# A change to a kernel

A Trainium2 kernel in raw Bass. Each change is traced through the code before it is run; then its result is given, and at the end why.

## The inputs

From the reference program:

~~~python
kernel_name = 'mk_gnn_preln_d4_gnn_r8_4d7754'
~~~

The reference program's inputs, by name, type and shape:

~~~text
x: float32 [12500, 64]
src: int32 [212500]
dst: int32 [212500]
edge_type_65: int32 [212500]
edge_weight: float32 [212500]
edge_weight1: float32 [212500, 1]
node_vec1: float32 [12500, 1]
L0_gnn_kernel: float32 [64, 64]
L0_gnn_bias: float32 [64]
L1_gnn_W: float32 [64, 64]
L1_gnn_b: float32 [64]
L1_gnn_w1: float32 [130, 64]
L1_gnn_b1: float32 [64]
L1_gnn_w2: float32 [64, 64]
L1_gnn_b2: float32 [64]
L1_gnn_w3: float32 [64, 1]
L1_gnn_b3: float32 [1]
L1_gnn_gamma: float32 [64]
L1_gnn_beta: float32 [64]
L2_gnn_W1: float32 [64, 64]
L2_gnn_a_src1: float32 [8, 8]
L2_gnn_a_dst1: float32 [8, 8]
L2_gnn_b1: float32 [64]
L2_gnn_W2: float32 [64, 64]
L2_gnn_a_src2: float32 [8, 8]
L2_gnn_a_dst2: float32 [8, 8]
L2_gnn_b2: float32 [64]
L2_gnn_W3: float32 [64, 64]
L2_gnn_a_src3: float32 [8, 8]
L2_gnn_a_dst3: float32 [8, 8]
L2_gnn_b3: float32 [64]
L3_gnn_W: float32 [2, 65, 64, 64]
L3_gnn_root: float32 [2, 64, 64]
L3_gnn_bias: float32 [2, 64]
L3_gnn_res_W: float32 [2, 64, 64]
L3_gnn_res_b: float32 [2, 64]
~~~

## The kernel

This version passes the check below. Parts that the changes do not touch are left out, as marked.

~~~python
from contextlib import ExitStack
import concourse.bass as bass
from concourse import mybir
F32, I32, BF16 = mybir.dt.float32, mybir.dt.int32, mybir.dt.bfloat16
ALU, ACT, AX = mybir.AluOpType, mybir.ActivationFunctionType, mybir.AxisListType
ENG = mybir.EngineType
ds = bass.ds
P = 128
N, E, D = 12500, 212500, 64
H = 8
R = 65
RT = R + 2
K = 8
CE = K * P
ET = 1664
EB = ET // P
EP = ET * P
CHUNKS = ET // K
NT = 100
NR = NT * P
G = 4
NB = 98
BT = 1768
BCHUNKS = BT // K
RW = 72
NW = 8
KA = 5
CLEARS = 48
ZERO = BT * RW // CLEARS
# ... lines 30 to 39 left out
class Chain:
    def __init__(self, eng, sem, base=0):
        self.eng, self.sem, self.base, self.n = eng, sem, base, 0
    def __call__(self, ins):
        self.n += 1
        ins.then_inc(self.sem, 1)
        self.eng.wait_ge(self.sem, self.base + self.n)
# ... lines 47 to 65 left out
def skewed(eng, first, second, count=CHUNKS):
    first(0, 0, 0)
    last = (count - 1) // 2
    with eng.Fori(0, last) as i:
        first(i * 2 + 1, 1, i)
        second(i * 2, 0, i)
        first(i * 2 + 2, 0, i + 1)
        second(i * 2 + 1, 1, i)
    if count % 2 == 0:
        first(count - 1, 1, last)
# ... lines 76 to 79 left out
def rounds(eng, steps, count=CHUNKS):
    def turn(t, i, q):
        for step, lead in steps:
            if not isinstance(t, int) or 0 <= t + lead < count:
                step(t + lead, (q + lead) % 4, i + (q + lead) // 4)
    for t in range(-max(lead for _, lead in steps), 0):
        turn(t, t // 4, t % 4)
    full = (count - max(lead for _, lead in steps)) // 4
    with eng.Fori(0, full) as i:
        for q in range(4):
            turn(i * 4 + q, i, q)
    for t in range(4 * full, count):
        turn(t, t // 4, t % 4)
def bases(nc, engine, base, c, first=0, count=K, top=N, per=K):
    _, regs = nc.values_load_multi_w_load_instructions(
        base[0:1, ds(c * per + first, count)], engines=(engine,), min_val=0, max_val=top,
# ... lines 96 to 101 left out
class Phase:
# ... lines 103 to 112 left out
    def sem(self, name):
        self.used.append(self.nc.alloc_semaphore(f"{self.name}_{name}"))
        return self.used[-1]
    def sems(self, names):
        return [self.sem(n) for n in names.split()]
    def sb(self, name, shape, dt=F32):
        return self.stack.enter_context(self.nc.sbuf_tensor(f"{self.name}_{name}", shape, dt))
    def ps(self, name, shape, dt=F32):
        return self.stack.enter_context(self.nc.psum_tensor(f"{self.name}_{name}", shape, dt))
def floor_by(chain, v, out, x, n):
# ... lines 123 to 136 stand in the diff
        rel16, in16 = (g.node[:, :, :].rearrange("p t d -> p (t d)")[:, n * EB * P // 2:(n + 1) * EB * P // 2].bitcast(
            BF16).rearrange("p (g e) -> p g e", e=P) for n in range(2))
        first_tile = ph.sb("first_tile", [P, EB, 1])
        dstf = g.sort[:, DST, :]
        turn = [ph.ps(f"turn{n}", [P, 512]) for n in range(4)]
        src_r, dst_r, prev_r, next_r, type_r = range(5)
        flat = EP - E
        with nc.Block() as block:
            @block.gpsimd
            def _(pool):
                nc.gpsimd.iota(g.iota[:, :], [[1, P]], base=0, channel_multiplier=0,
                               allow_small_or_imprecise_dtypes=True).then_inc(const, 1)
                nc.gpsimd.iota(g.lane[:, 0:1], [[0, 1]], base=0, channel_multiplier=1,
                               allow_small_or_imprecise_dtypes=True).then_inc(const, 1)
                nc.gpsimd.memset(g.ident[:, :], 0.0).then_inc(const, 1)
                nc.gpsimd.memset(g.upper[:, :], 1.0).then_inc(const, 1)
                nc.gpsimd.memset(g.heads[:, :], 1.0).then_inc(const, 1)
                pool.wait_ge(const, 5)
                nc.gpsimd.affine_select(out=g.ident[:, :], in_=g.ident[:, :], compare_op=ALU.not_equal,
                                        fill=1.0, base=0, pattern=[[-1, P]], channel_multiplier=1).then_inc(const, 1)
                nc.gpsimd.affine_select(out=g.upper[:, :], in_=g.upper[:, :], compare_op=ALU.is_gt,
                                        fill=0.0, base=0, pattern=[[1, P]], channel_multiplier=-1).then_inc(const, 1)
                hv = g.heads[:, 0:D].rearrange("p (h c) -> p h c", h=H)
                nc.gpsimd.affine_select(out=hv, in_=hv, compare_op=ALU.is_equal, fill=0.0, base=0,
                                        pattern=[[-1, H], [0, D // H]], channel_multiplier=1).then_inc(const, 1)
                iv = g.heads[:, D:D + 2 * H].rearrange("p (a h) -> p a h", a=2)
                nc.gpsimd.affine_select(out=iv, in_=iv, compare_op=ALU.is_equal, fill=0.0, base=0,
                                        pattern=[[0, 2], [-1, H]], channel_multiplier=1).then_inc(const, 1)
                pool.wait_ge(const, 9)
# ... lines 166 to 171 stand in the diff
                             (g.ew_p, g.ew), (g.ew1_p, g.ew1.rearrange("e o -> (e o)"))):
                    sp.dma_start(d[16:16 + E].rearrange("(a b) -> a b", a=20), a.rearrange("(a b) -> a b", a=20)
                                 ).then_inc(loaded, 16)
                sp.wait_ge(padded, 5)
                for d, p in ((g.src_p, 0), (g.dst_p, 0), (g.type_p, 1)):
                    sp.dma_start(d[16 + E:16 + EP].rearrange("(a b) -> a b", b=4), padi[0:flat // 4, 4 * p:4 * p + 4]
                                 ).then_inc(loaded, 16)
                for d in (g.ew_p, g.ew1_p):
                    sp.dma_start(d[16 + E:16 + EP].rearrange("(a b) -> a b", b=4), padf[0:flat // 4, 0:4]
                                 ).then_inc(loaded, 16)
                for at in (0, 16 + EP):
                    sp.dma_start(g.dst_p[at:at + 16].rearrange("(a b) -> a b", a=4), padi[0:4, 8:12]).then_inc(loaded, 16)
                sp.wait_ge(loaded, 12 * 16)
                for n, (d, off) in enumerate(((g.src_p, 16), (g.dst_p, 16), (g.dst_p, 15), (g.dst_p, 17),
# ... lines 186 to 203 stand in the diff
                nc.vector.memset(padi[:, 0:4], N).then_inc(padded, 1)
# ... lines 205 to 210 stand in the diff
                dve.wait_ge(rows_in, 7 * 16)
                for n in range(5):
                    chain(nc.vector.tensor_copy(rows[n][:, :, :], raw[n][:, :, :]))
                chain(nc.vector.tensor_tensor(rel16[:, :, :], rows[dst_r][:], rows[dst_r][:, :, 0:1].broadcast_to([P, EB, P]),
                                              ALU.subtract))
                chain(nc.vector.tensor_tensor(begins[:, :, :], rows[dst_r][:], rows[prev_r][:], ALU.not_equal))
                chain(nc.vector.tensor_tensor(rows[next_r][:], rows[dst_r][:], rows[next_r][:], ALU.not_equal))
                chain(nc.vector.tensor_scalar(mask[:, 1], rows[next_r][:], -BIG, None, ALU.mult))
                floor_by(chain, nc.vector, first_tile[:, :, :], rows[dst_r][:, :, 0:1], P)
                chain(nc.vector.tensor_scalar(first_tile[:, :, :], first_tile[:, :, :], float(P), None, ALU.mult))
                chain(nc.vector.tensor_tensor(in16[:, :, :], rows[dst_r][:], first_tile[:, :, :].broadcast_to([P, EB, P]),
                                              ALU.subtract))
                nc.vector.tensor_scalar(mask[:, 0], begins[:, :, :], -BIG, None, ALU.mult).then_inc(stored, 1)
                bank = 0
                for t, field in ((g.edges, SRC), (g.sort, DST), (g.edges, TYPE), (g.sort, EW), (g.sort, EW1),
                                 (g.edges, END)):
                    for b in range(0, EB, 4):
                        w = min(4, EB - b) * P
                        o = t[:, field, b * P:b * P + w]
                        dve.wait_ge(turned, bank + 1)
                        nc.vector.tensor_copy(o, turn[bank % 2][:, 0:w]).then_inc(copied, 1)
                        bank += 1
                dve.wait_ge(copied, bank)
                nc.vector.tensor_copy(g.base[0:1, :], dstf[0:1, :]).then_inc(copied, 1)
                for n, o in enumerate(range(0, ET, 512)):
                    w = min(512, ET - o)
                    dve.wait_ge(turned, bank + 1 + n)
                    nc.vector.tensor_tensor(g.edges[:, REL, o:o + w], dstf[:, o:o + w], turn[2 + n % 2][:, 0:w],
                                            ALU.subtract).then_inc(copied, 1)
                dve.wait_ge(copied, bank + 5)
# ... lines 241 to 244 left out
            def _(pe):
                pe.wait_ge(const, 9)
                pe.wait_ge(step, 8)
                bank = 0
                for src in (rows[src_r], rows[dst_r], rows[type_r], raw[5], raw[6], rows[next_r]):
                    for b in range(0, EB, 4):
                        if bank >= 2:
                            pe.wait_ge(copied, bank - 1)
                        for k in range(b, min(b + 4, EB)):
# ... lines 254 to 257 left out
                pe.wait_ge(copied, bank)
                pe.wait_ge(padded, 1)
                for n, o in enumerate(range(0, ET, 512)):
                    w = min(512, ET - o)
                    if n >= 2:
                        pe.wait_ge(copied, bank + 1 + n - 1)
                    nc.tensor.matmul(turn[2 + n % 2][:, 0:w], g.ones[0:1, :], dstf[0:1, o:o + w], start=True,
                                     stop=True).then_inc(turned, 1)
def power(nc, g, act, asked, given, n, data):
    act.wait_ge(asked, n)
    nc.scalar.activation(g.root[:, 0, :], data, ACT.Ln).then_inc(given, 1)
    act.wait_ge(given, 2 * n - 1)
    nc.scalar.activation(g.root[:, 0, :], g.root[:, 0, :], ACT.Exp, scale=-0.5).then_inc(given, 1)
def ask_power(nc, g, dve, chain, asked, given, n, data, exponent):
    dve.sem_inc(asked, 1)
    dve.wait_ge(given, 2 * n)
# ... lines 274 to 282 left out
def layernorm_relu(nc, g, dve, chain, x, h, sq, stat, asked, given, n=1):
# ... lines 284 to 287 left out
    chain(v.tensor_tensor(sq[:, :, :], h, h, ALU.mult))
    chain(v.tensor_reduce(stat[:, 1, :], sq[:, :, :], AX.X, ALU.add))
    chain(v.tensor_scalar(stat[:, 1, :], stat[:, 1, :], 1.0 / D, 1e-5, ALU.mult, ALU.add))
    ask_power(nc, g, dve, chain, asked, given, n, stat[:, 1, :], -0.5)
    chain(v.tensor_tensor(h, h, spread(stat[:, 1, :], D), ALU.mult))
    chain(v.tensor_scalar(h, h, 0.0, None, ALU.max))
def nodes_view(t, cols=slice(0, D)):
# ... lines 295 to 316 stand in the diff
            def _(act):
                power(nc, g, act, asked, given, 1, stat[:, 1, :])
def project(nc, g, name, weights, stores, first=None, dots=None, split=None, split_cols=slice(D + H, D + 2 * H),
            keep=None):
    cols = len(weights) * D
    extra = 2 * H if dots else 0
    groups = NT // G
    with Phase(nc, name) as ph:
        (w_in, staged, turned, turned_c, hidden, hidden_c, made, made_c, dotted) = ph.sems(
            "w_in staged turned turned_c hidden hidden_c made made_c dotted")
        step, mark, mark_a = ph.sems("step mark mark_a")
        put = [ph.sem(f"put{s}") for s in range(2)]
        puts = len(stores) + (split is not None)
        wide = split_cols.stop - split_cols.start
        parts, rest = ph.sb("parts", [P, 2, G, 3, wide], BF16), ph.sb("rest", [P, G, wide])
# ... lines 332 to 342 left out
        loads = sum(m is not None for m in weights) + (2 if first else 0) + (2 if dots else 0)
        with nc.Block() as block:
            @block.sync
            def _(sp):
# ... lines 347 to 350 left out
                if first:
                    sp.dma_start(w1[:, :], first[0]).then_inc(w_in, 16)
                    sp.dma_start(b1[:, :], first[1].unsqueeze(1)).then_inc(w_in, 16)
# ... lines 354 to 387 left out
            def _(dve):
# ... lines 389 to 392 left out
                def head(t, s, i):
                    dve.wait_ge(turned, ready(t))
                    dve.wait_ge(hidden if first else made, free2(t))
                    nc.vector.tensor_copy(ft[:, s, :], psf[s][:, :]).then_inc(turned_c, 1)
                def tail(t, s, i):
# ... lines 398 to 408 left out
                    if splits:
# ... lines 410 to 416 left out
                        chain(nc.vector.tensor_copy(p2, rest[:, :, :]))
# ... lines 418 to 420 left out
            def _(pe):
# ... lines 422 to 430 left out
                def tail(t, s, i):
# ... lines 432 to 434 left out
                    if first:
# ... lines 436 to 452 left out
def prime(eng, ph, g, sems):
    spot = ph.sb("prime", [1, len(sems), 16])
    for n, sem in enumerate(sems):
        eng.dma_start(spot[0:1, n, :], g.w["L0_gnn_bias"][16 * n:16 * n + 16].unsqueeze(0)).then_inc(sem, 16)
def bucket_places(nc, g):
    with Phase(nc, "hist") as ph:
        split, counted, kept, mark_a = ph.sems("split counted kept mark_a")
        step, asked, told, turned, taken, numbered, stored = ph.sems("step asked told turned taken numbered stored")
# ... lines 461 to 463 left out
        hi, first = ph.sb("hi", [1, BT]), ph.sb("first", [1, BCHUNKS])
        tile_no, begun = ph.sb("tile_no", [NB, BT]), ph.sb("begun", [NB, BT], BF16)
        place, rest = ph.sb("place", [P, EB, NB]), ph.sb("rest", [P, EB, NB])
        parts = ph.sb("parts", [P, 3, EB, NB], BF16)
        ps_n = [ph.ps(f"n{s}", [P, 512]) for s in range(2)]
        ps_h = [ph.ps(f"h{s}", [P, 512]) for s in range(2)]
        ps_t = [ph.ps(f"t{s}", [P, 512]) for s in range(4)]
        pieces = [(n, o, min(512, BT - o)) for n, o in enumerate(range(0, BT, 512))]
        groups = [(n, 4 * n, min(4, EB - 4 * n)) for n in range((EB + 3) // 4)]
        with nc.Block() as block:
            @block.gpsimd
# ... lines 475 to 480 stand in the diff
                def body(c, s, i):
                    dve.wait_ge(counted, free2(c))
                    nc.vector.tensor_tensor(one[:, s], repeat(g.iota[:, 0:NB], K),
                                            spread(g.sort[:, HI, ds(c * K, K)], NB), ALU.is_equal).then_inc(split, 1)
                pairs(dve, body)
            @block.tensor
            def _(pe):
                pe.sem_inc(counted, START)
                def body(c, s, i):
                    pe.wait_ge(split, ready(c))
                    pe.wait_ge(kept, free2(c))
                    for k in range(K):
                        last = nc.tensor.matmul(ps_n[s][0:NB, k:k + 1], one[:, s, k, :], g.ones16[:, 0:1], start=True,
                                                stop=True)
                    last.then_inc(counted, 1)
                pairs(pe, body)
            @block.scalar
            def _(act):
                act.sem_inc(kept, START)
                def body(c, s, i):
                    act.wait_ge(counted, ready(c))
                    alone(act, mark_a)
                    nc.scalar.activation(cnt[:, ds(c * K, K)], ps_n[s][0:NB, 0:K], ACT.Copy).then_inc(kept, 1)
                pairs(act, body)
        with nc.Block() as block:
            @block.vector
            def _(dve):
                v = nc.vector
                chain = Chain(dve, step)
# ... lines 510 to 514 left out
                dve.sem_inc(asked, 1)
# ... lines 516 to 522 left out
                dve.sem_inc(asked, 1)
# ... lines 524 to 527 left out
                chain(v.tensor_tensor(rest[:, :, :], place[:, :, :], parts[:, 0], ALU.subtract))
                chain(v.tensor_copy(parts[:, 1], rest[:, :, :]))
                chain(v.tensor_tensor(rest[:, :, :], rest[:, :, :], parts[:, 1], ALU.subtract))
                chain(v.tensor_copy(parts[:, 2], rest[:, :, :]))
# ... lines 532 to 542 left out
            def _(pe):
                pe.wait_ge(asked, 1)
                nc.tensor.matmul(ps_n[0][0:NB, 0:1], g.upper[0:NB, 0:NB], col[:, 0:1], start=True, stop=True).then_inc(told, 1)
                pe.wait_ge(asked, 2)
# ... lines 547 to 557 left out
            def _(sp):
                sp.wait_ge(taken, 1)
                for a in range(3):
                    sp.dma_start(g.place_rows[a, :].rearrange("(j p b) -> p j b", p=P, b=NB), parts[:, a]).then_inc(stored, 16)
                sp.wait_ge(stored, 48)
def edges_ordered(nc, g):
    with Phase(nc, "order") as ph:
        (turned, looked, weighed, filled, members, counted, count_c, split, ranked, placed) = ph.sems(
            "turned looked weighed filled members counted count_c split ranked placed")
        step_c, step_p, opened, cleared, inverted, kept, mark_a = ph.sems(
            "step_c step_p opened cleared inverted kept mark_a")
        rel_in, win, landed = ([ph.sem(f"{n}{q}") for q in range(4)] for n in ("rel_in", "win", "landed"))
# ... lines 570 to 592 left out
        with nc.Block() as block:
# ... lines 594 to 600 left out
                    sp.dma_start(place[:, s, :], g.place_rows[:, ds(c * (K * NB), K * NB)]).then_inc(win[q], 16)
                    for k, b in enumerate(bases(nc, ENG.SP, g.base, c)):
                        sp.dma_start(table[:, s, k, :], g.gcn_table16[ds(b, P), :]).then_inc(win[q], 16)
                rounds(sp, [(load, 0)])
                sp.dma_start(g.edges_kept, g.edges[:, :, :].rearrange("p f t -> p (f t)")).then_inc(kept, 16)
                sp.dma_start(g.base_kept, g.base[:, :]).then_inc(kept, 16)
                sp.wait_ge(kept, 32)
            @block.gpsimd
            def _(pool):
                prime(pool, ph, g, landed)
                pool.wait_ge(g.zeroed, 16 * CLEARS)
                def send(c, q, i):
                    pool.wait_ge(filled, ready(c))
                    pool.wait_ge(placed, ready(c))
                    pool.sem_inc(opened, 1)
                    for k in range(K):
                        nc.gpsimd.indirect_dma_start(g.bucket[:, :],
                                                     bass.IndirectOffsetOnAxis(ap=index[:, q, k:k + 1], axis=0),
                                                     rec[:, q, k, :], None).then_inc(landed[q], 16)
                rounds(pool, [(send, 0)])
# ... lines 621 to 623 left out
            def _(act):
                for q in (weighed, filled):
                    act.sem_inc(q, START)
                act.wait_ge(cleared, 3)
# ... lines 628 to 642 left out
            def _(dve):
# ... lines 644 to 646 left out
                v.memset(counts[:, :], 0.0).then_inc(cleared, 1)
                v.memset(rec[:, :, :, :], 0.0).then_inc(cleared, 1)
                v.tensor_copy(iota, g.iota[:, :]).then_inc(cleared, 1)
                dve.wait_ge(cleared, 3)
# ... lines 651 to 669 left out
                def add(k):
                    def step(c, q, i):
# ... lines 672 to 759 left out
            def _(dve):
                chain = Chain(dve, inverted)
                chain(nc.vector.tensor_scalar(g.node[:, :, 0:R], g.node[:, :, 0:R], 1.0, None, ALU.max))
                chain(nc.vector.reciprocal(g.node[:, :, 0:R], g.node[:, :, 0:R]))
            @block.sync
            def _(sp):
                sp.wait_ge(inverted, 2)
                sp.dma_start(nodes_view(g.inv_count, slice(0, R)), g.node[:, :, 0:R]).then_inc(kept, 16)
                sp.wait_ge(kept, 48)
def sum_gcn(nc, g):
    with Phase(nc, "gsum") as ph:
        members, apart, drawn, rest0, part2, summed, added, sorted_c, cleared, turned, copied, stored = ph.sems(
            "members apart drawn rest0 part2 summed added sorted_c cleared turned copied stored")
        mark_a, mark_p = ph.sems("mark_a mark_p")
        rec_in = [ph.sem(f"rec_in{q}") for q in range(4)]
# ... lines 775 to 777 left out
        rest, last_part = ph.sb("rest", [P, 2, K, D]), ph.sb("last_part", [P, 2, K, D], BF16)
# ... lines 779 to 781 left out
        rows = g.bucket.rearrange("(n p k) f -> n p (k f)", p=P, k=K)
# ... lines 783 to 788 left out
        with nc.Block() as block:
            @block.sync
            def _(sp):
                def load(c, q, i):
                    sp.wait_ge(summed, free4(c))
                    sp.wait_ge(sorted_c, free4(c))
                    sp.dma_start(rec[:, q].rearrange("p k f -> p (k f)"),
                                 rows[ds(c, 1), :, :].rearrange("o p f -> (o p) f")).then_inc(rec_in[q], 16)
                rounds(sp, [(load, 0)], BCHUNKS)
# ... lines 798 to 819 left out
            def _(dve):
# ... lines 821 to 823 left out
                v.memset(zeros[:, :], 0.0).then_inc(cleared, 1)
                v.memset(g.sums[:, :, :], 0.0).then_inc(cleared, 1)
                dve.wait_ge(cleared, 2)
# ... lines 827 to 848 left out
            def _(pe):
                pe.sem_inc(summed, START)
                pe.wait_ge(cleared, 1)
# ... lines 852 to 868 left out
        with nc.Block() as block:
            @block.tensor
            def _(pe):
                for n, o, w in tiles:
                    if n >= 2:
                        pe.wait_ge(copied, n - 1)
                    nc.tensor.transpose(ps_lo[n % 2][0:w, 0:P], g.sorted[:, 2, o:o + w], g.ident[:, :]).then_inc(turned, 1)
            @block.scalar
            def _(act):
                for n, o, w in tiles:
                    act.wait_ge(turned, n + 1)
                    nc.scalar.activation(lo16[0:w, n, :], ps_lo[n % 2][0:w, 0:P], ACT.Copy).then_inc(copied, 1)
            @block.sync
            def _(sp):
                full = BT // P
                sp.wait_ge(copied, len(tiles))
                sp.dma_start(g.lo_rows[0:full * P * P].rearrange("(n p e) -> p n e", p=P, e=P), lo16[:, 0:full, :]
                             ).then_inc(stored, 16)
                sp.dma_start(g.lo_rows[full * P * P:BT * P].rearrange("(p e) -> p e", e=P), lo16[0:BT - full * P, full, :]
                             ).then_inc(stored, 16)
                sp.wait_ge(stored, 32)
def after_gcn(nc, g):
    with Phase(nc, "gcn_end") as ph:
        loaded, step, stored, done, asked, given = ph.sems("loaded step stored done asked given")
        x, total, stat = ph.sb("x", [P, NT, D]), g.sums, ph.sb("stat", [P, 2, NT])
        bias = ph.sb("bias", [P, D])
        with nc.Block() as block:
            @block.sync
            def _(sp):
                sp.dma_start(x[:, :, :], nodes_view(g.xs)).then_inc(loaded, 16)
                sp.dma_start(bias[:, :], g.w["L0_gnn_bias"].partition_broadcast(P)).then_inc(loaded, 16)
                sp.wait_ge(done, 1)
                sp.dma_start(nodes_view(g.xs), x[:, :, :]).then_inc(stored, 16)
                sp.wait_ge(stored, 16)
            @block.vector
            def _(dve):
                chain = Chain(dve, step)
                dve.wait_ge(loaded, 32)
                chain(nc.vector.tensor_tensor(total[:, :, :], total[:, :, :], repeat(bias[:, :], NT), ALU.add))
                chain(nc.vector.tensor_scalar(total[:, :, :], total[:, :, :], 0.0, None, ALU.max))
                chain(nc.vector.tensor_tensor(x[:, :, :], x[:, :, :], total[:, :, :], ALU.add))
                dve.sem_inc(done, 1)
                layernorm_relu(nc, g, dve, chain, x, g.node[:, :, 0:D], total, stat, asked, given)
            @block.scalar
            def _(act):
                power(nc, g, act, asked, given, 1, stat[:, 1, :])
# ... lines 915 to 918 left out
def hyperbolic_in(nc, g):
    with Phase(nc, "log") as ph:
        step, ready_x, stored, asked, given, logs = ph.sems("step ready_x stored asked given logs")
        sq, rest, stat = ph.sb("sq", [P, NT, D]), g.sums, ph.sb("stat", [P, 5, NT])
        x = g.node
        d, t, q, yn = (stat[:, n, :] for n in range(4))
        with nc.Block() as block:
            @block.sync
            def _(sp):
                sp.wait_ge(ready_x, 1)
                sp.dma_start(nodes_view(g.hyp_dst), sq[:, :, :]).then_inc(stored, 16)
                sp.wait_ge(stored, 16)
            @block.scalar
            def _(act):
                power(nc, g, act, asked, given, 1, q)
                act.wait_ge(ready_x, 2)
                nc.scalar.activation(d, t, ACT.Ln, bias=1.0).then_inc(logs, 1)
                power(nc, g, act, asked, given, 2, yn)
# ... lines 937 to 965 left out
def edges_hyperbolic(nc, g):
    w = g.w
    with Phase(nc, "hyp") as ph:
        (staged, gather_at, turned, looked, squared, rooted, argued, geo, joined, h_kept, flat, flat_c, members) = ph.sems(
# ... lines 970 to 988 left out
        part, rest = ph.sb("part", [P, 2, K, D]), ph.sb("rest", [P, 2, K, D])
# ... lines 990 to 1006 left out
        with nc.Block() as block:
# ... lines 1008 to 1025 left out
            def _(pool):
                def gather(c, q, i):
                    pool.wait_ge(joined, free4(c))
                    pool.wait_ge(h_kept, free4(c))
                    pool.wait_ge(gather_at, ready(c))
                    pool.sem_inc(opened, 1)
                    for k in range(K):
                        nc.gpsimd.indirect_dma_start(
                            from_dst[:, q, k, :], None, g.hyp_dst[:, :],
                            bass.IndirectOffsetOnAxis(ap=src_at[:, q, k:k + 1], axis=0)).then_inc(got[q], 16)
                rounds(pool, [(gather, 0)], BCHUNKS)
# ... lines 1037 to 1092 left out
            def _(dve):
# ... lines 1094 to 1181 left out
                def first_rest(c, q, i):
                    dve.wait_ge(weighted, ready(c))
                    whole = flat_of(part[:, q % 2])
                    v.tensor_tensor(flat_of(rest[:, q % 2]), whole, upper(whole), ALU.subtract).then_inc(rest0, 1)
                def third_part(c, q, i):
                    dve.wait_ge(rest0, ready(c))
                    whole = flat_of(rest[:, q % 2])
                    v.tensor_tensor(flat_of(last_part[:, q % 2]), whole, upper(whole), ALU.subtract).then_inc(part2, 1)
                def pair_d1(c, q, i):
                    dve.wait_ge(geo, ready(c))
                    whole = pair[:, q, 0:2, :].rearrange("p a r -> p (a r)")
# ... lines 1193 to 1208 left out
            def _(pe):
# ... lines 1210 to 1215 left out
                def look(c, q, i):
# ... lines 1217 to 1220 left out
                    for k in range(K):
                        own = g.here[:, ds(regs[k], 1), :, :].rearrange("p o a d -> p (o a) d")
# ... lines 1223 to 1274 left out
def columns_to_nodes(nc, g, outer, sums, rows, ps):
    with Phase(nc, outer.name + "_turn") as ph:
        turned, copied = ph.sems("turned copied")
        with nc.Block() as block:
            @block.tensor
            def _(pe):
                for t in range(NT // G):
                    if t >= 2:
                        pe.wait_ge(copied, t - 1)
                    for j in range(G):
                        at = (t * G + j) * P
                        last = nc.tensor.transpose(ps[t % 2][:, j * rows:(j + 1) * rows], sums[0:rows, at:at + P],
                                                   g.ident[0:rows, 0:rows])
                    last.then_inc(turned, 1)
            @block.vector
            def _(dve):
                for t in range(NT // G):
                    dve.wait_ge(turned, t + 1)
                    nc.vector.tensor_copy(g.node[:, t * G:(t + 1) * G, 0:rows],
                                          ps[t % 2][:, 0:G * rows].rearrange("p (j r) -> p j r", j=G)).then_inc(copied, 1)
def after_hyperbolic(nc, g):
    with Phase(nc, "hyp_end") as ph:
        loaded, step, stored, done, asked, given, acted = ph.sems("loaded step stored done asked given acted")
        x, y, stat = ph.sb("x", [P, NT, D]), g.sums, ph.sb("stat", [P, 4, NT])
# ... lines 1299 to 1304 left out
            def _(sp):
                sp.dma_start(x[:, :, :], nodes_view(g.xs)).then_inc(loaded, 16)
                sp.dma_start(h, nodes_view(g.hyp_dst, slice(2 * D, 3 * D))).then_inc(loaded, 16)
                sp.dma_start(gamma[:, :], g.w["L1_gnn_gamma"].partition_broadcast(P)).then_inc(loaded, 16)
                sp.dma_start(beta[:, :], g.w["L1_gnn_beta"].partition_broadcast(P)).then_inc(loaded, 16)
                sp.wait_ge(done, 4)
                sp.dma_start(nodes_view(g.xs), x[:, :, :]).then_inc(stored, 16)
                sp.wait_ge(stored, 16)
            @block.scalar
            def _(act):
                power(nc, g, act, asked, given, 1, stat[:, 1, :])
                power(nc, g, act, asked, given, 2, stat[:, 2, :])
                act.wait_ge(done, 2)
                nc.scalar.activation(stat[:, 3, :], stat[:, 2, :], ACT.Tanh, scale=0.5).then_inc(acted, 1)
                act.wait_ge(done, 3)
                nc.scalar.activation(y[:, :, :], y[:, :, :], ACT.Silu).then_inc(acted, 1)
                power(nc, g, act, asked, given, 3, stat[:, 1, :])
# ... lines 1322 to 1361 left out
def edges_attention(nc, g, name):
    with Phase(nc, name) as ph:
# ... lines 1364 to 1367 left out
        step_a, step_b, step_c, opened, cleared, mark_a, mark_p, far_off, far = ph.sems(
# ... lines 1369 to 1371 left out
        rows = D + 2 * H
# ... lines 1373 to 1393 left out
        with nc.Block() as block:
# ... lines 1395 to 1410 left out
            def _(pool):
                def gather(c, q, i):
                    pool.wait_ge(filled, free4(c))
                    pool.wait_ge(gather_at, ready(c))
                    pool.sem_inc(opened, 1)
                    for k in range(K):
                        nc.gpsimd.indirect_dma_start(
                            from_src[:, q, k, :], None, g.gat_src[:, :],
                            bass.IndirectOffsetOnAxis(ap=src_at[:, q, k:k + 1], axis=0)).then_inc(got[q], 16)
                rounds(pool, [(gather, 0)])
# ... lines 1421 to 1468 left out
            def _(dve):
# ... lines 1470 to 1535 left out
                def add(k):
                    def step(c, q, i):
# ... lines 1538 to 1554 left out
            def _(pe):
# ... lines 1556 to 1558 left out
                def read_dst(c, q, i):
# ... lines 1560 to 1564 left out
                    for k in range(K):
                        own = g.gat_here[:, ds(regs[k], 2), :, :]
# ... lines 1567 to 1587 left out
                def product(h):
                    def step(c, q, i):
# ... lines 1590 to 1600 left out
def after_attention(nc, g, name, bias, last):
    with Phase(nc, name) as ph:
        loaded, step, stored, done, asked, given, exps = ph.sems("loaded step stored done asked given exps")
        tab, ad = ph.sb("tab", [P, NT, D + H]), ph.sb("ad", [P, NT, H])
        top, own = ph.sb("top", [P, NT, H]), ph.sb("own", [P, NT, H])
        bv, stat = ph.sb("bv", [P, D]), ph.sb("stat", [P, 2, NT])
# ... lines 1607 to 1612 left out
        with nc.Block() as block:
            @block.sync
            def _(sp):
                sp.dma_start(tab[:, :, :], nodes_view(g.gat_src, slice(0, D + H))).then_inc(loaded, 16)
                sp.dma_start(ad[:, :, :], nodes_view(g.gat_dst, slice(0, H))).then_inc(loaded, 16)
                sp.dma_start(bv[:, :], bias.partition_broadcast(P)).then_inc(loaded, 16)
                if last:
                    sp.dma_start(x[:, :, :], nodes_view(g.xs)).then_inc(loaded, 16)
                    sp.wait_ge(done, 1)
                    sp.dma_start(nodes_view(g.xs), x[:, :, :]).then_inc(stored, 16)
                    sp.wait_ge(stored, 16)
            @block.scalar
            def _(act):
                act.wait_ge(exps, 1)
                nc.scalar.activation(top[:, :, :], top[:, :, :], ACT.Exp).then_inc(exps, 1)
                nc.scalar.activation(own[:, :, :], own[:, :, :], ACT.Exp).then_inc(exps, 1)
                if last:
                    power(nc, g, act, asked, given, 1, stat[:, 1, :])
            @block.vector
            def _(dve):
                v = nc.vector
                chain = Chain(dve, step)
                dve.wait_ge(loaded, 16 * (4 if last else 3))
# ... lines 1636 to 1658 left out
def typed_tables(nc, g, name, weights, root, res_w):
    with Phase(nc, name) as ph:
        w_in, staged, turned, turned_c, made, even, odd, mark_a = ph.sems(
            "w_in staged turned turned_c made even odd mark_a")
        put = [ph.sem(f"put{s}") for s in range(2)]
# ... lines 1664 to 1669 left out
        rows = g.typed.rearrange("(n r) d -> n (r d)", r=RT)
        n_even, n_odd = 5, 4
        def copied(q, t):
# ... lines 1673 to 1680 left out
        with nc.Block() as block:
            @block.sync
            def _(sp):
# ... lines 1684 to 1689 left out
                def store(t, s, i):
                    for q in (8, 7):
                        sem, value = copied(q, t)
                        sp.wait_ge(sem, value)
                    sp.dma_start(rows[ds(t * P, P), :], res[:, s, :]).then_inc(put[s], 16)
                pairs(sp, store, NT)
                for s in range(2):
                    sp.wait_ge(put[s], 16 * (NT // 2) + 16)
            @block.scalar
            def _(act):
                act.sem_inc(staged, START)
                act.sem_inc(even, n_even)
                def stage_twice(t, p, i):
                    s = p % 2
                    act.wait_ge(turned, free2(t))
                    alone(act, mark_a)
                    nc.scalar.activation(stage[:, s], g.node[:, ds(t, 1), 0:D].broadcast_to([P, 2, D]), ACT.Copy
                                         ).then_inc(staged, 1)
                def out(t, p, i):
                    copy_out(act, lambda o, a: nc.scalar.activation(o, a, ACT.Copy), 0, t, p, i)
                rounds(act, [(stage_twice, 3), (out, 0)], NT)
            @block.vector
            def _(dve):
                v = nc.vector
                dve.sem_inc(turned_c, START)
                dve.sem_inc(odd, n_odd)
                def keep(t, p, i):
                    dve.wait_ge(turned, ready(t))
                    if not isinstance(t, int) or t >= 4:
                        dve.wait_ge(made, (t - 1) * len(groups))
                    v.tensor_copy(ft[:, p, :], psf[p % 2][:, 0:P]).then_inc(turned_c, 1)
                def out(t, p, i):
                    copy_out(dve, v.tensor_copy, 1, t, p, i)
                rounds(dve, [(keep, 2), (out, 0)], NT)
            @block.tensor
            def _(pe):
# ... lines 1726 to 1734 left out
                def products(t, p, i):
                    pe.wait_ge(turned_c, ready(t))
                    for q, r, m, half, o in groups:
                        sem, value = copied(q - 6, t) if q >= 6 else copied(q + 6 if q < 3 else q, t - 1)
                        pe.wait_ge(sem, value)
# ... lines 1740 to 1743 left out
def edges_relational(nc, g, name, first):
    with Phase(nc, name) as ph:
        (staged, gather_at, members, turned, turned_c, inverse, chosen, filled, summed, added) = ph.sems(
            "staged gather_at members turned turned_c inverse chosen filled summed added")
        step_a, step_b, opened, cleared, mark_a = ph.sems("step_a step_b opened cleared mark_a")
        win, got = ([ph.sem(f"{n}{q}") for q in range(4)] for n in ("win", "got"))
# ... lines 1750 to 1764 left out
        with nc.Block() as block:
            if first:
                @block.sync
                def _(sp):
                    def load(c, q, i):
                        sp.wait_ge(inverse, free2(c))
                        for k, b in enumerate(bases(nc, ENG.SP, g.base, c)):
                            sp.dma_start(table[:, q % 2, k, :], g.inv_count[ds(b, P), :]).then_inc(win[q], 16)
                    rounds(sp, [(load, 0)])
            @block.gpsimd
            def _(pool):
                def gather(c, q, i):
                    pool.wait_ge(filled, free4(c))
                    pool.wait_ge(gather_at, ready(c))
                    pool.sem_inc(opened, 1)
                    for k in range(K):
                        nc.gpsimd.indirect_dma_start(
                            from_src[:, q, k, :], None, g.typed[:, :],
                            bass.IndirectOffsetOnAxis(ap=src_at[:, q, k:k + 1], axis=0)).then_inc(got[q], 16)
                rounds(pool, [(gather, 0)])
# ... lines 1785 to 1805 left out
            def _(dve):
# ... lines 1807 to 1812 left out
                v.memset(sums[:, :], 0.0).then_inc(cleared, 1)
                v.tensor_copy(iota, g.iota[:, :]).then_inc(cleared, 1)
                dve.wait_ge(cleared, 2)
# ... lines 1816 to 1845 left out
                def add(k):
                    def step(c, q, i):
# ... lines 1848 to 1864 left out
            def _(pe):
# ... lines 1866 to 1882 left out
                def product(h):
                    def step(c, q, i):
# ... lines 1885 to 1901 left out
        def _(dve):
            nc.vector.scalar_tensor_tensor(g.typed_at[:, SIDX, :], g.edges[:, SRC, :], float(RT), g.edges[:, TYPE, :],
                                           ALU.mult, ALU.add)
def after_relational(nc, g, name, bias, res_bias, last):
    with Phase(nc, name) as ph:
        loaded, step, stored, done = ph.sems("loaded step stored done")
        own = ph.sb("own", [P, NT, 2 * D])
# ... lines 1909 to 1911 left out
        full, rest = N // P, N % P
        with nc.Block() as block:
            @block.sync
            def _(sp):
                sp.dma_start(own[:, :, :], nodes_view(g.typed.rearrange("(n r) d -> n (r d)", r=RT), slice(R * D, RT * D))
                             ).then_inc(loaded, 16)
                sp.dma_start(bv[:, 0, :], bias.partition_broadcast(P)).then_inc(loaded, 16)
                sp.dma_start(bv[:, 1, :], res_bias.partition_broadcast(P)).then_inc(loaded, 16)
                if last:
                    sp.dma_start(x[:, :, :], nodes_view(g.xs)).then_inc(loaded, 16)
                    sp.wait_ge(done, 1)
                    sp.dma_start(g.out[0:full * P, :].rearrange("(t p) d -> p t d", p=P), x[:, 0:full, :]
                                 ).then_inc(stored, 16)
                    sp.dma_start(g.out[full * P:N, :], x[0:rest, full, :]).then_inc(stored, 16)
                    sp.wait_ge(stored, 32)
            @block.vector
            def _(dve):
                v = nc.vector
                chain = Chain(dve, step)
                dve.wait_ge(loaded, 16 * (4 if last else 3))
                chain(v.tensor_tensor(h, h, own[:, :, 0:D], ALU.add))
                chain(v.tensor_tensor(h, h, repeat(bv[:, 0, :], NT), ALU.add))
                chain(v.tensor_scalar(h, h, 0.0, None, ALU.max))
                chain(v.tensor_tensor(own[:, :, D:2 * D], own[:, :, D:2 * D], repeat(bv[:, 1, :], NT), ALU.add))
                chain(v.tensor_scalar(own[:, :, D:2 * D], own[:, :, D:2 * D], 0.0, None, ALU.max))
                chain(v.tensor_tensor(h, h, own[:, :, D:2 * D], ALU.add))
# ... lines 1938 to 1942 left out
def gnn_kernel(nc, w, out, upto=99):
# ... lines 1944 to 1955 left out
    g.bucket = dram("bucket", (BT * P, RW))
# ... lines 1957 to 1963 left out
    with Phase(nc, "all") as ph:
        g.node = ph.sb("node", [P, NT, D + 2 * H])
# ... lines 1966 to 1968 left out
        g.iota, g.ident, g.upper = (ph.sb(n, [P, P]) for n in ("iota", "ident", "upper"))
        g.ident16, g.upper16, g.ones16, g.iota16 = (ph.sb(n, [P, P], BF16) for n in ("ident16", "upper16", "ones16", "iota16"))
        g.root = ph.sb("root", [P, 2, NT])
        g.lane = ph.sb("lane", [P, 1])
        g.ones = ph.sb("ones", [1, P])
        g.heads = ph.sb("heads", [H, D + 2 * H])
        with Phase(nc, "by_dst") as own:
# ... lines 1976 to 1983 stand in the diff
            edges_ordered(nc, g)
        with Phase(nc, "by_src") as own:
            g.sorted, g.sums = own.sb("sorted", [P, 3, BT]), own.sb("sums", [P, NT, D])
            g.here = own.sb("here", [P, NT, 3, 2 * D], BF16)
            sum_gcn(nc, g)
            after_gcn(nc, g)
            hyperbolic_in(nc, g)
            project(nc, g, "hyp_in", [w["L1_gnn_w1"][0:D, :], w["L1_gnn_w1"][D:2 * D, :], None],
                    [(g.hyp_dst, slice(D, 3 * D), slice(D, 3 * D))],
                    first=(w["L1_gnn_W"], w["L1_gnn_b"]), keep=g.here[:, :, :, D:2 * D], split_cols=slice(0, D))
            edges_hyperbolic(nc, g)
            after_hyperbolic(nc, g)
        with Phase(nc, "again") as own:
            g.edges, g.base = own.sb("edges", [P, FIELDS, ET]), own.sb("base", [1, ET], I32)
            again = own.sem("again")
            g.gat_here = own.sb("gat_here", [P, NT, 3, H], BF16)
            g.base_tile, tile_row = own.sb("base_tile", [1, ET], I32), own.sb("tile_row", [1, 2, ET])
            tiled = own.sem("tiled")
            with nc.Block() as block:
                @block.sync
                def _(sp):
                    sp.dma_start(g.edges[:, :, :].rearrange("p f t -> p (f t)"), g.edges_kept).then_inc(again, 16)
                    sp.dma_start(g.base[:, :], g.base_kept).then_inc(again, 16)
                    sp.wait_ge(again, 32)
                @block.vector
                def _(dve):
                    dve.wait_ge(again, 32)
                    chain = Chain(dve, tiled)
                    chain(nc.vector.tensor_copy(tile_row[:, 0, :], g.base[:, :]))
                    floor_by(chain, nc.vector, tile_row[:, 1, :], tile_row[:, 0, :], P)
                    chain(nc.vector.tensor_copy(g.base_tile[:, :], tile_row[:, 1, :]))
# ... lines 2015 to 2020 left out
            g.typed_at = own.sb("typed_at", [P, 2, ET])
# ... lines 2022 to 2043 left out
~~~

## The check

Each version is built for the chip and then run in the instruction-level simulator with its race detector on. The run must end, and the outputs must be finite and agree with the reference within bounds. A version can fail by a data race, a semaphore race, a deadlock, NaN or inf, wrong values, a read of memory that it has not written, or a refusal by the build. The simulator fills memory that was never written with NaN and refuses most reads of bytes that still belong to an earlier tile.

## Change 1, to the kernel above

~~~diff
--- before.py
+++ after.py
@@ -123,14 +123,20 @@
     chain(v.tensor_scalar(out, x, 1.0 / n, -(n - 1) / (2.0 * n), ALU.mult, ALU.add))
     chain(v.tensor_scalar(out, out, MAGIC, None, ALU.add))
     chain(v.tensor_scalar(out, out, MAGIC, None, ALU.subtract))
+def clear_buckets(nc, g, pool, first, last):
+    rows = g.bucket.rearrange("(p w) f -> p (w f)", p=P)
+    for n in range(first, last):
+        if n >= 2:
+            pool.wait_ge(g.zeroed, 16 * (n - 1))
+        nc.gpsimd.dma_start(rows[:, n * ZERO:(n + 1) * ZERO], g.zero[:, :]).then_inc(g.zeroed, 16)
 def prepare(nc, g):
     with Phase(nc, "prep") as ph:
-        loaded, padded, const, turned, copied, step, stored, rows_in = ph.sems(
-            "loaded padded const turned copied step stored rows_in")
+        loaded, padded, const, turned, copied, step, stored, rows_in, x_in = ph.sems(
+            "loaded padded const turned copied step stored rows_in x_in")
         padi = ph.sb("padi", [P, 16], I32)
         padf = ph.sb("padf", [P, 16])
         raw = [ph.sb(f"raw{n}", [P, EB, P], I32 if n < 5 else F32) for n in range(7)]
-        rows = [ph.sb(f"rows{n}", [P, EB, P]) for n in range(5)]
+        rows = [raw[n][:, :, :].bitcast(F32) for n in range(5)]
         begins = g.node[:, :, :].rearrange("p t d -> p (t d)")[:, EB * P:2 * EB * P].rearrange("p (g e) -> p g e", e=P)
         mask = g.node[:, :, :].rearrange("p t d -> p (t d)")[:, 2 * EB * P:3 * EB * P].bitcast(BF16).rearrange(
             "p (n g e) -> p n g e", n=2, e=P)
@@ -166,6 +172,10 @@
                 nc.gpsimd.tensor_copy(g.ident16[:, :], g.ident[:, :])
                 nc.gpsimd.tensor_copy(g.upper16[:, :], g.upper[:, :])
                 nc.gpsimd.tensor_copy(g.iota16[:, :], g.iota[:, :])
+                pool.wait_ge(padded, 7)
+                pool.wait_ge(rows_in, 7 * 16)
+                pool.wait_ge(x_in, 32)
+                clear_buckets(nc, g, pool, 0, 8)
             @block.sync
             def _(sp):
                 for d, a in ((g.src_p, g.src), (g.dst_p, g.dst), (g.type_p, g.etype),
@@ -186,18 +196,16 @@
                                               (g.type_p, 16), (g.ew_p, 16), (g.ew1_p, 16))):
                     sp.dma_start(raw[n][:, :, :], d[off:off + EP].rearrange("(g p e) -> p g e", p=P, e=P)
                                  ).then_inc(rows_in, 16)
+                sp.wait_ge(padded, 7)
+                full, rest = N // P, N % P
+                sp.dma_start(g.x_all[:, 0:full, :], g.x[0:full * P, :].rearrange("(t p) d -> p t d", p=P)).then_inc(x_in, 16)
+                sp.dma_start(g.x_all[0:rest, full, :], g.x[full * P:N, :]).then_inc(x_in, 16)
                 sp.wait_ge(stored, 1)
                 for n, m in enumerate((g.first_mask, g.last_mask)):
                     sp.dma_start(m[0:EP].rearrange("(g p e) -> p g e", p=P, e=P), mask[:, n, :, :]).then_inc(loaded, 16)
                 sp.dma_start(g.rel_rows[0:EP].rearrange("(g p e) -> p g e", p=P, e=P), rel16[:, :, :]).then_inc(loaded, 16)
                 sp.dma_start(g.in_rows[0:EP].rearrange("(g p e) -> p g e", p=P, e=P), in16[:, :, :]).then_inc(loaded, 16)
                 sp.wait_ge(loaded, 16 * 16)
-            @block.scalar
-            def _(act):
-                act.wait_ge(padded, 6)
-                flat = g.bucket.rearrange("(p w) f -> p (w f)", p=P)
-                for n in range(CLEARS):
-                    act.dma_start(flat[:, n * ZERO:(n + 1) * ZERO], g.zero[:, :]).then_inc(g.zeroed, 16)
             @block.vector
             def _(dve):
                 nc.vector.memset(g.ones[:, :], 1.0).then_inc(padded, 1)
@@ -205,6 +213,7 @@
                 nc.vector.memset(padi[:, 4:8], 0).then_inc(padded, 1)
                 nc.vector.memset(padi[:, 8:12], -1).then_inc(padded, 1)
                 nc.vector.memset(padf[:, :], 0.0).then_inc(padded, 1)
+                nc.vector.memset(g.x_all[:, N // P:NT, :], 0.0).then_inc(padded, 1)
                 nc.vector.memset(g.zero[:, :], 0.0).then_inc(padded, 1)
                 nc.vector.memset(g.ones16[:, :], 1.0)
                 chain = Chain(dve, step)
@@ -295,22 +304,18 @@
     return t[0:NR, cols].rearrange("(t p) d -> p t d", p=P)
 def begin(nc, g):
     with Phase(nc, "begin") as ph:
-        loaded, step, cleared, stored, asked, given = ph.sems("loaded step cleared stored asked given")
-        x, sq, stat = ph.sb("x", [P, NT, D]), ph.sb("sq", [P, NT, D]), ph.sb("stat", [P, 2, NT])
-        full, rest = N // P, N % P
+        step, stored, asked, given = ph.sems("step stored asked given")
+        x, sq, stat = g.x_all, ph.sb("sq", [P, NT, D]), ph.sb("stat", [P, 2, NT])
         with nc.Block() as block:
+            @block.gpsimd
+            def _(pool):
+                clear_buckets(nc, g, pool, 8, 18)
             @block.sync
             def _(sp):
-                sp.wait_ge(cleared, 1)
-                sp.dma_start(x[:, 0:full, :], g.x[0:full * P, :].rearrange("(t p) d -> p t d", p=P)).then_inc(loaded, 16)
-                sp.dma_start(x[0:rest, full, :], g.x[full * P:N, :]).then_inc(loaded, 16)
-                sp.wait_ge(loaded, 32)
                 sp.dma_start(nodes_view(g.xs), x[:, :, :]).then_inc(stored, 16)
                 sp.wait_ge(stored, 16)
             @block.vector
             def _(dve):
-                nc.vector.memset(x[:, full:NT, :], 0.0).then_inc(cleared, 1)
-                dve.wait_ge(loaded, 32)
                 chain = Chain(dve, step)
                 layernorm_relu(nc, g, dve, chain, x, g.node[:, :, 0:D], sq, stat, asked, given)
             @block.scalar
@@ -475,6 +480,7 @@
             def _(pool):
                 nc.gpsimd.iota(tile_no[:, :], [[1, BT]], base=0, channel_multiplier=0,
                                allow_small_or_imprecise_dtypes=True).then_inc(numbered, 1)
+                clear_buckets(nc, g, pool, 18, CLEARS)
             @block.vector
             def _(dve):
                 dve.sem_inc(split, START)
@@ -1976,8 +1982,10 @@
             g.edges, g.sort = own.sb("edges", [P, FIELDS, ET]), own.sb("sort", [P, SORTS, ET])
             g.base = own.sb("base", [1, ET], I32)
             g.zero, g.zeroed = own.sb("zero", [P, ZERO]), own.sem("zeroed")
-            prepare(nc, g)
-            begin(nc, g)
+            with Phase(nc, "whole") as whole:
+                g.x_all = whole.sb("x_all", [P, NT, D])
+                prepare(nc, g)
+                begin(nc, g)
             project(nc, g, "gcn_in", [w["L0_gnn_kernel"]], [(g.gcn_table, slice(0, D), slice(0, D))],
                     split=g.gcn_table16, split_cols=slice(0, D))
             bucket_places(nc, g)
~~~

### Trace

1. The diff, hunk by hunk.
 - `clear_buckets` is new: Pool DMAs from `g.zero` to `g.bucket`, counted on `g.zeroed`, with a wait when `n >= 2`.
 - `prepare`: adds semaphore `x_in`. The five `rows` buffers become float views of `raw[0..4]`.
 - Pool in `prepare`: waits on `padded` 7, `rows_in` 112 and `x_in` 32, then clears 0 to 7.
 - Sync in `prepare`: waits on `padded` 7 and loads `g.x_all` with two DMAs. The Activation block with its 48 clears is removed.
 - Vector in `prepare`: one memset of `g.x_all[:, N // P:NT, :]`, counted on `padded`.
 - `begin`: its loads, its memset, `loaded` and `cleared` go. `x` is now `g.x_all`. Pool clears 8 to 17.
 - `bucket_places`: Pool clears 18 to 47 after the iota.
 - Outer code: Phase `whole` holds `x_all` around `prepare` and `begin`.

2. Space. Five `rows` buffers of 13 * 128 * 4 = 6656 bytes go, 33280 bytes in all. `x_all` adds 100 * 64 * 4 = 25600 bytes, so `prepare` shrinks. `begin` swaps its own `x` for `x_all` of the same size. No space question remains.

3. Does the in-place conversion destroy an input? `nc.vector.tensor_copy(rows[n][:, :, :], raw[n][:, :, :])` now reads int32 and writes float32 at the same addresses.
 - Both sides are 4 bytes wide with the same pattern, so each element is read before its own word is written. In a two-port mode the two halves are disjoint, each with itself as destination. The Trainium skill's VectorE page reports damage for shifted overlap, and here the shift is zero.
 - The printed code does not use the integers of `raw[0..4]` again. The tensor engine's list takes `rows[src_r], rows[dst_r], rows[type_r], raw[5], raw[6], rows[next_r]`.
 - `pe.wait_ge(step, 8)` still covers five copies, `rel16` (6), `begins` (7) and `next_r` (8). Later Vector steps write `mask`, `first_tile` and `in16`, not `rows`. The view closes.

4. Count of `padded`: ones 1, padi 2, 3 and 4, padf 5, `x_all` 6, `zero` 7. The Sync wait for 5 still covers padi and padf, because one FIFO engine makes the increments. The waits for 7 cover both `x_all` and `zero`. The removed Activation wait for 6 leaves nothing behind. The counts agree.

5. Is all of `x_all` written before `begin` reads it?
 - N // P = 97 and rest = 12500 - 12416 = 84. The memset fills tiles 97 to 99. The first DMA fills 0 to 96 and the second fills partitions 0 to 83 of tile 97.
 - The second DMA overlaps the memset, and `sp.wait_ge(padded, 7)` stands before it.
 - Sync does not wait for `x_in`, but Pool does: `pool.wait_ge(x_in, 32)`, the full count of two DMAs. Pool's block cannot end before both loads land, and the next block's readers come after the block's end, the same join by which `g.node` passes from one block to the next.
 - In `begin`, Sync only reads `x` and waits on `stored` 16 before the space is released. This access closes.

6. Could the waits form a cycle? Pool in `prepare` waits for Vector memsets and Sync loads. Neither waits for the clears. `stored` comes from Vector, which needs `rows_in` and not the Pool tail. No cycle exists.

7. Is the cleared range complete and legal? ZERO = 1768 * 72 / 48 = 2652, and 48 * 2652 = 127296 = 1768 * 72. Ranges 0 to 7, 8 to 17 and 18 to 47 make 48 disjoint column pieces. Source and destination are both `[128, 2652]` float32, with no cast, SBUF to DRAM. The consumer keeps `pool.wait_ge(g.zeroed, 16 * CLEARS)`, which is 768, the sum of all the increments. The scatter therefore follows every clear.

8. What can meet the waits inside `clear_buckets`? The lines are `pool.wait_ge(g.zeroed, 16 * (n - 1))` and `.then_inc(g.zeroed, 16)`.
 - Trip n = 0: issue, 16 pending. Trip n = 1: issue, 32 pending. Trip n = 2: wait for 16 while clears 0 and 1 are both in flight.
 - Clear 0 alone gives 16. Clear 1 alone gives 16. A mixture of their per-engine increments also gives 16.
 - Middle trip n = 18, in another block: 18 clears have been issued, 288 possible, and the wait is for 272.
 - Last trip n = 47: 47 issued, 752 possible, wait for 736.

9. Does the shared Pool queue order clears 0 and 1? The Trainium skill's DMA page says that two DMAs through one engine are not ordered in their writes, that SWDGE posts a +1 from each of 16 independently finishing engines, and that two in-flight DMAs sharing one semaphore let the lower wait pass on the later DMA's increments. It asks for one semaphore per in-flight slot. So the order is not given by the queue.

10. Does the ambiguity damage data? The wait only throttles issue. `g.zero` is read-only after its memset, and the pieces are disjoint. The final wait for 768 is unambiguous. No data race or wrong value follows. What remains is the semaphore itself: a threshold that different increments can meet.

11. Is the pattern covered by the earlier form? The removed Activation loop had no intermediate wait, only the full 768. Other printed DMA waits are full counts of what was issued (`loaded` 12 * 16, `rows_in` 7 * 16, `stored` 48), and the ring buffers keep a semaphore per slot, such as `landed` and `win`. The partial wait is new in this change.

12. Remaining places. In `bucket_places`, the iota carries its own `numbered` increment before the clears, and the clears touch no buffer of that phase. In `begin`, Pool touches only `g.zero` and `g.bucket`. Phase ends do not own `g.zeroed`, which belongs to `by_dst`.

13. Weighing. The view of `raw`, the early load of `x` and the clear ranges all close. The one open fault is the wait at n = 2, with 32 possible and 16 asked, where either DMA's increments can satisfy it. It appears on every run of the code, though harmless to the data. Whether the detector treats one Pool queue as ordered cannot be settled from the printed lines, so a pass remains quite possible. The forecast is a semaphore race at the first throttle wait on `g.zeroed`.

Verdict before the run: it fails with a semaphore race (chance of passing: 42 in 100).

### Result

The version failed with a semaphore race.

~~~text
SemaphoreRace: Pool (I-74) waits for semaphore $100 by_dst_zeroed >= 16, which can be met by Pool (I-71) (incremented it to 16) and also by Pool (I-72) (incremented it to 32): on hardware the wait may pass after either.
~~~

## Trying a fix

Steps 8 and 13 already locate the fault: I-74 is the `n = 2` wait for 16 on `by_dst_zeroed`, while I-71 and I-72 are clears 0 and 1, both in flight. Two alternating semaphores keep two clears outstanding; the scatter must then await both totals.

~~~diff
--- before.py
+++ after.py
@@ -128,6 +128,6 @@
     for n in range(first, last):
         if n >= 2:
-            pool.wait_ge(g.zeroed, 16 * (n - 1))
-        nc.gpsimd.dma_start(rows[:, n * ZERO:(n + 1) * ZERO], g.zero[:, :]).then_inc(g.zeroed, 16)
+            pool.wait_ge(g.zeroed[n % 2], 16 * (n // 2))
+        nc.gpsimd.dma_start(rows[:, n * ZERO:(n + 1) * ZERO], g.zero[:, :]).then_inc(g.zeroed[n % 2], 16)
 def prepare(nc, g):
     with Phase(nc, "prep") as ph:
@@ -615,5 +615,6 @@
             def _(pool):
                 prime(pool, ph, g, landed)
-                pool.wait_ge(g.zeroed, 16 * CLEARS)
+                for zeroed in g.zeroed:
+                    pool.wait_ge(zeroed, 8 * CLEARS)
                 def send(c, q, i):
                     pool.wait_ge(filled, ready(c))
@@ -1982,5 +1983,5 @@
             g.edges, g.sort = own.sb("edges", [P, FIELDS, ET]), own.sb("sort", [P, SORTS, ET])
             g.base = own.sb("base", [1, ET], I32)
-            g.zero, g.zeroed = own.sb("zero", [P, ZERO]), own.sem("zeroed")
+            g.zero, g.zeroed = own.sb("zero", [P, ZERO]), own.sems("zeroed0 zeroed1")
             with Phase(nc, "whole") as whole:
                 g.x_all = whole.sb("x_all", [P, NT, D])
~~~

Before clear `n`, its semaphore has received exactly `n // 2` clears, so `16 * (n // 2)` demands all of them; clear `n` increments it only after the wait. Each semaphore ends at 24 * 16 = 384, which is `8 * CLEARS`. One more semaphore is allocated. The remaining risks are a left-out use of `g.zeroed` and a later fault in the new `x_all` handoff, so a pass is likely but not certain. Chance of passing: 86 in 100.

The patched version passed the check.

The pass confirms, in the simulator, that no throttle wait can be met any more by a clear that it does not count; the patched version was not run on a chip. The patch cures the fault and keeps the whole change, with up to two clears in flight. It gives up only that either of two outstanding clears could release the next: clear `n` now needs clear `n - 2` itself. No other printed wait needs mending.

## Why change 1 failed

The rule is in the message, and the Trainium skill's DMA page gives the same arithmetic: DMAs in flight on one semaphore can fill each other's count. Among DMAs in flight on one semaphore, an increment that a wait does not count is safe only if it is ordered after that wait or after the increments counted. One issuing queue gives neither for two clears in flight. Before the change the 48 clears had no partial wait, only the full 768.

On a chip the early pass would only let a further clear be issued sooner. `g.zero` is just read, the pieces are disjoint, and the failing version's wait for `16 * CLEARS`, all 768, still precedes the scatter. By the printed code the data would not be harmed; not run.

The trace in hindsight. The forecast was right, by the real cause. Step 8 decided it, and step 10 rightly separated the semaphore fault from data damage.

Step 13 left open whether the detector treats one Pool queue as ordered, and that was a fair doubt. The result settles it: the detector does not take the queue as ordering the two clears, which agrees with what step 9 says of the chip.

Step 5 leaned on a join between blocks that no printed line spells out, and the patched version, which keeps that order, supports it in the simulator.

To carry over. When a change throttles DMAs with a partial wait on one shared semaphore, compare the value waited for with the total that may have been issued on it by then. If more may have been issued than is asked, the surplus still in flight can satisfy the wait, even from one queue, unless it is ordered after the increments that the wait counts.
